# A change to a kernel

A Trainium2 kernel in Tile for eight cores. Each change is traced through the code before it is run; then its result is given, and at the end why.

## The inputs

From the reference program:

~~~python
kernel_name = 'mk_prb_d1_jaxref_r8_c9dc63'
_drawn_inputs = setup_float32
def setup_float32(seed: int=0):
    np.random.seed(seed)
    _w = jnp.asarray
    def _L0_attn_setup():
        import jax, jax.numpy as jnp
        import numpy as np
        HEADS = 16
        SCALE = 8.0
        EPS = 1e-12
        def _l2norm(t):
            n = jnp.sqrt(jnp.sum(t * t, axis=-1, keepdims=True))
            return t / jnp.maximum(n, EPS)
        key = jax.random.key(0)
        k0, k1, k2, k3, k4 = jax.random.split(key, 5)
        b, n, d = (1, 512, 128)
        w_scale = 1.0 / np.sqrt(d)
        return {'x': jax.random.normal(k0, (b, n, d), dtype=jnp.float32), 'Wq': jax.random.normal(k1, (d, d), dtype=jnp.float32) * w_scale, 'Wk': jax.random.normal(k2, (d, d), dtype=jnp.float32) * w_scale, 'Wv': jax.random.normal(k3, (d, d), dtype=jnp.float32) * w_scale, 'Wo': jax.random.normal(k4, (d, d), dtype=jnp.float32) * w_scale}
    _L0_attn_in = _L0_attn_setup()
    def _L0_ffn_setup():
        import jax, jax.numpy as jnp
        import numpy as np
        B, S, H, M, E, K = (4, 256, 128, 512, 8, 2)
        key = jax.random.key(0)
        ks = jax.random.split(key, 6)
        x = jax.random.normal(ks[0], (B, S, H), dtype=jnp.float32)
        Wr = jax.random.normal(ks[1], (E, H), dtype=jnp.float32) * (1.0 / np.sqrt(H))
        W1 = jax.random.normal(ks[2], (E, M, H), dtype=jnp.float32) * np.sqrt(2.0 / (H + M))
        b1 = jax.random.normal(ks[3], (E, M), dtype=jnp.float32) * 1e-06
        W2 = jax.random.normal(ks[4], (E, H, M), dtype=jnp.float32) * np.sqrt(2.0 / (H + M))
        b2 = jax.random.normal(ks[5], (E, H), dtype=jnp.float32) * 1e-06
        return {'x': x, 'Wr': Wr, 'W1': W1, 'b1': b1, 'W2': W2, 'b2': b2}
    _L0_ffn_in = _L0_ffn_setup()
    _d = {'L0_attn_x': _L0_attn_in['x'], 'L0_attn_Wq': _L0_attn_in['Wq'], 'L0_attn_Wk': _L0_attn_in['Wk'], 'L0_attn_Wv': _L0_attn_in['Wv'], 'L0_attn_Wo': _L0_attn_in['Wo'], 'L0_ffn_Wr': _L0_ffn_in['Wr'], 'L0_ffn_W1': _L0_ffn_in['W1'], 'L0_ffn_b1': _L0_ffn_in['b1'], 'L0_ffn_W2': _L0_ffn_in['W2'], 'L0_ffn_b2': _L0_ffn_in['b2']}
    _x0 = _d['L0_attn_x']
    _d['L0_attn_x'] = jax.random.normal(jax.random.fold_in(jax.random.key(0), 1), (16, 512, 128), dtype=_x0.dtype)
    del _x0
    return _d
def setup_float32(seed=0):
    import zlib
    import numpy as np
    out = dict(_drawn_inputs(seed))
    spreads = {}
    factors = {}
    for name, (base, spread) in spreads.items():
        noise = np.random.default_rng([zlib.crc32(name.encode()), seed]).standard_normal(out[name].shape)
        drawn = base * np.exp(spread * noise) if base else spread * noise
        out[name] = jnp.asarray(drawn.astype(out[name].dtype))
    for name, factor in factors.items():
        out[name] = (out[name] * factor).astype(out[name].dtype)
    return out
def setup_inputs():
    return {k: jnp.asarray(v).astype(jnp.bfloat16) for k, v in setup_float32(0).items()}
~~~

## The kernel

This version passes the check below. Parts that the changes do not touch are left out, as marked.

~~~python
import math
from concourse import mybir
import concourse.bass as bass
from concourse.masks import make_identity
BF = mybir.dt.bfloat16
F32 = mybir.dt.float32
U32 = mybir.dt.uint32
I32 = mybir.dt.int32
AF = mybir.ActivationFunctionType
ALU = mybir.AluOpType
AX = mybir.AxisListType
ET = mybir.EngineType
CORES = [list(range(8))]
CAP = 64
def input_shard_spec():
    return {"L0_attn_x": (("core_a", "core_b", "hbm"), None, None)}
def kernel(tc, ins, outs):
    nc = tc.nc
    x = ins["L0_attn_x"]
    W1, b1, W2, b2 = (ins["L0_ffn_" + n] for n in ("W1", "b1", "W2", "b2"))
    out = outs[0][:, :, :]
    with (
# ... lines 23 to 26 left out
        tc.psum_pool(name="pav", bufs=1) as pav,
        tc.psum_pool(name="pm", bufs=2) as pm,
        tc.manual_schedule(engines={ET.PE, ET.Activation, ET.DVE, ET.Pool}),
    ):
        def T(shape, dt, name):
            return cp.tile(shape, dt, name=name)
# ... lines 33 to 46 left out
        nc.sync.dma_start_transpose(xTf[:, :, 0:512], x[0])
        nc.scalar.dma_start(out=x_sb[:, 0:4], in_=xr[:, 0:4])
        nc.sync.dma_start(out=wqkv[:, 2], in_=ins["L0_attn_Wv"][:, :])
        nc.sync.dma_start(out=x_sb[:, 4:8], in_=xr[:, 4:8])
        nc.sync.dma_start_transpose(xTf[:, :, 512:1024], x[1])
        w1f = w1T[:].rearrange("p e c m -> p (e c m)").unsqueeze(1)
        w2f = w2T[:].rearrange("p c e h -> p c (e h)")
        W1r, W2r = W1.rearrange("e m h -> (e m) h"), W2.rearrange("e h m -> (e h) m")
        for i in range(2):
            nc.sync.dma_start_transpose(w1f[:, :, i * 2048:(i + 1) * 2048], W1r[i * 2048:(i + 1) * 2048])
            nc.sync.dma_start_transpose(w2f[:, :, i * 512:(i + 1) * 512], W2r[i * 512:(i + 1) * 512])
        nc.sync.dma_start(out=b1s[:], in_=b1[:, :])
        nc.sync.dma_start(out=wo[:], in_=ins["L0_attn_Wo"][:, :])
        nc.sync.dma_start(out=x2[:], in_=x.rearrange("b (t p k) d -> p (b t) (k d)", p=128, k=2))
        nc.gpsimd.dma_start(out=wr[:], in_=ins["L0_ffn_Wr"][:, :])
        eps = T([128, 1], F32, "eps")
        nc.gpsimd.memset(eps[:], 1e-5)
        ident = T([128, 128], BF, "ident")
        make_identity(nc, ident[:])
        msk = T([128, 16], F32, "msk")
        nc.gpsimd.memset(msk[:], 1.0)
        nc.gpsimd.affine_select(msk[:], msk[:], pattern=[[-8, 16]], compare_op=ALU.is_ge, fill=0.0, base=0, channel_multiplier=1)
        nc.gpsimd.affine_select(msk[:], msk[:], pattern=[[8, 16]], compare_op=ALU.is_ge, fill=0.0, base=7, channel_multiplier=-1)
        mskp = T([128, 16, 2], BF, "mskp")
        nc.gpsimd.tensor_copy(mskp[:], msk[:].unsqueeze(2).to_broadcast([128, 16, 2]))
        va = T([128, 8, 16, 9], BF, "va")
        for b in range(2):
            nc.gpsimd.memset(va[:, b * 4:b * 4 + 4, :, 8:9], 1.0)
        tri = T([128, 128], BF, "tri")
        nc.gpsimd.memset(tri[:], 1.0)
        nc.gpsimd.affine_select(tri[:], tri[:], pattern=[[1, 128]], compare_op=ALU.is_gt, fill=0.0, base=0, channel_multiplier=-1)
        trii = T([128, 128], BF, "trii")
        nc.gpsimd.memset(trii[:], 1.0)
        nc.gpsimd.affine_select(trii[:], trii[:], pattern=[[1, 128]], compare_op=ALU.is_ge, fill=0.0, base=0, channel_multiplier=-1)
        iota8 = T([128, 8], F32, "iota8")
        nc.gpsimd.iota(iota8[:], pattern=[[1, 8]], base=0, channel_multiplier=0, allow_small_or_imprecise_dtypes=True)
        ones1 = T([128, 1], F32, "ones1")
        nc.gpsimd.memset(ones1[:], 1.0)
        iotac = T([128, CAP], BF, "iotac")
        nc.gpsimd.iota(iotac[:], pattern=[[1, CAP]], base=1, channel_multiplier=0, allow_small_or_imprecise_dtypes=True)
        iota256 = T([128, 256], BF, "iota256")
        nc.gpsimd.iota(iota256[:], pattern=[[1, 2], [2, 128]], base=0, channel_multiplier=0, allow_small_or_imprecise_dtypes=True)
        inf = T([128, 8, 8, 2], BF, "inf")
        for par in range(2):
            nc.gpsimd.iota(inf[:, par::2, :, 0], pattern=[[0, 4], [0, 8]], base=128 * par, channel_multiplier=1, allow_small_or_imprecise_dtypes=True)
        rlog = T([128, 8], F32, "rlog")
        wall = T([128, 400], BF, "wall")
        st = T([128, 8, 6], F32, "st")
        mv = T([128, 8, 2], F32, "mv")
        stdx = T([128, 1], F32, "stdx")
        rstd = T([128, 8], F32, "rstd")
        fl = T([128, 8], F32, "fl")
        ss = T([128, 8, 32], F32, "ss")
        rin = T([128, 8, 32], F32, "rin")
        raw = T([128, 4, 384], F32, "raw")
        qx = T([128, 2, 16, 512], BF, "qx")
        qT = T([128, 2, 512], BF, "qT")
        kT = T([128, 2, 512], BF, "kT")
        b1T = T([128, 4, 8], F32, "b1T")
        cent = T([128, 128], BF, "cent")
        comb = T([128, 8, 2, 256], BF, "comb")
        y = T([128, 8, 4, 128], BF, "y")
        gx = T([64, 2, 64], BF, "gx")
        gT = T([128, 4, 2, 128], BF, "gT")
        sinf = T([128, 8, 4, 2], F32, "sinf")
        tokp = T([128, 8, 4, 2], BF, "tokp")
        xn = T([128, 8, 128], BF, "xn")
        disp = T([128, 8, 8, 2, CAP], BF, "disp")
        xs = T([128, 8, 8, CAP], BF, "xs")
        o = T([128, 8, 16, 8], BF, "o")
        gateb = T([128, 8, 8], BF, "gateb")
        own = [T([128, 256], BF, f"own{i}") for i in range(4)]
        acc3 = T([128, 256], F32, "acc3")
        oT3 = [T([128, 2, 128], BF, f"oT3{a}") for a in range(2)]
        every = [T([128, 8, 256], BF, f"every{i}") for i in range(4)]
        for par in range(2):
            nc.gpsimd.memset(disp[:, par::2, :, 1 - par], 0.0)
        nc.gpsimd.memset(b2s[:], 0.0)
        for t in range(8):
            nc.sync.dma_start(out=b2s[8 * t:8 * t + 8], in_=b2[:, :])
        def bnst(*ts):
            for t in ts:
                nc.vector.bn_stats(st[:, t], x_sb[:, t])
        def stats(R):
            for t in range(R.start, R.stop):
                nc.vector.bn_aggr(mv[:, t], st[:, t])
            nc.vector.tensor_scalar(fl[:, R], mv[:, R, 1], 1e-5, 1e-24, op0=ALU.add, op1=ALU.mult)
        def rstd_of(R):
            nc.scalar.activation(rlog[:, R], mv[:, R, 1], AF.Ln, bias=eps[:])
            nc.scalar.activation(rstd[:, R], rlog[:, R], AF.Exp, scale=-0.5)
        def floor(R):
            n = R.stop - R.start
            nc.vector.tensor_tensor(ss[:, R], ss[:, R], fl[:, R].unsqueeze(2).to_broadcast([128, n, 32]), op=ALU.max)
        def masks(b, hs, half=None):
            if half == 0 and len(hs) == 1:
                nc.vector.tensor_scalar(qx[:, b, hs[0], 0:256], qT[:, b, 0:256], msk[:, hs[0]:hs[0] + 1], None, op0=ALU.mult)
                return
            if half is None:
                for h in hs:
                    nc.vector.tensor_scalar(qx[:, b, h], qT[:, b], msk[:, h:h + 1], None, op0=ALU.mult)
                return
            C, n, h0 = slice(half * 256, half * 256 + 256), len(hs), hs[0]
            nc.vector.tensor_tensor(
                qx[:, b, h0:h0 + n, C].rearrange("p h (i k) -> p h i k", k=2),
                qT[:, b, C].rearrange("p (i k) -> p i k", k=2).unsqueeze(1).to_broadcast([128, n, 128, 2]),
                mskp[:, h0:h0 + n].unsqueeze(2).to_broadcast([128, n, 128, 2]), op=ALU.mult)
        wrf = T([8, 128], F32, "wrf")
        wrm = T([8, 1], F32, "wrm")
        wrh = T([8, 2, 128], BF, "wrh")
        def router_w():
            nc.vector.tensor_reduce(wrm[:], wr[:], op=ALU.add, axis=AX.X)
            nc.vector.tensor_scalar(wrm[:], wrm[:], 1.0 / 128.0, None, op0=ALU.mult)
            nc.vector.tensor_scalar(wrf[:], wr[:], wrm[:], None, op0=ALU.subtract)
            nc.vector.tensor_copy(wrh[:, 0], wrf[:])
            nc.vector.tensor_tensor(wrh[:, 1], wrf[:], wrh[:, 0], op=ALU.subtract)
        def router_wT():
            pwr = pm.tile([128, 2, 8], BF, name="pwr", tag="m")
            for i in range(2):
                nc.tensor.transpose(pwr[:, i], wrh[:, i], ident[0:8, 0:8])
            nc.vector.tensor_copy(wall[:, 384:400], pwr[:].rearrange("p a e -> p (a e)"))
        def xn_some(*ts):
            for t in ts:
                nc.gpsimd.tensor_scalar(xn[:, t], x_sb[:, t], mv[:, t, 0:1], rstd[:, t:t + 1], op0=ALU.subtract, op1=ALU.mult)
        def warm(pool, tag, n):
            wt = pool.tile([128, 512], F32, name="wt", tag=tag)
            for _ in range(n):
                nc.tensor.matmul(wt[:], lhsT=xT[:, 0], rhs=xT[:, 0:4].rearrange("p t i -> p (t i)"), start=True, stop=True)
        nc.scalar.preload_act_table_set("natural_log_exp_and_others")
        nc.vector.tensor_scalar(cent[:], ident[:], -1.0 / 128.0, None, op0=ALU.add)
        wf = wqkv[:].rearrange("p a f -> p (a f)")
        pw = pm.tile([128, 256], F32, name="pw", tag="m")
        nc.tensor.matmul(pw[:], lhsT=cent[:], rhs=wf[:, 0:256], start=True, stop=True)
        nc.scalar.copy(wall[:, 0:256], pw[:])
        router_w()
        bnst(0, 1)
        stats(slice(0, 2))
        prs = [pu.tile([128, 2, 256], F32, name="pr", tag="u"), pav.tile([128, 2, 256], F32, name="pr1", tag="av0")]
        sqs = []
        for i in range(2):
            for j in range(2):
                nc.tensor.matmul(prs[i][:, j], lhsT=xT[:, i * 2 + j], rhs=wall[:, 0:256], start=True, stop=True)
            sqs.append(wp.tile([128, 2, 256], F32, name="sq"))
            nc.scalar.activation(sqs[i][:], prs[i][:], AF.Square)
        pwv = pm.tile([128, 128], F32, name="pwv", tag="m")
        nc.tensor.matmul(pwv[:], lhsT=cent[:], rhs=wf[:, 256:384], start=True, stop=True)
        warm(pu, "u", 5)
        nrm = T([128, 4, 32], F32, "nrm")
        def qk_norm(i):
            R = slice(2 * i, 2 * i + 2)
            nc.vector.tensor_reduce(ss[:, R], sqs[i][:].rearrange("p t (h d) -> p t h d", d=8), op=ALU.add, axis=AX.X)
        def qk_rsqrt(i):
            R = slice(2 * i, 2 * i + 2)
            nc.scalar.activation(nrm[:, R], ss[:, R], AF.Ln, scale=2.0 ** 40)
            nc.scalar.activation(rin[:, R], nrm[:, R], AF.Exp, bias=20 * math.log(2.0), scale=-0.5)
# ... lines 201 to 207 left out
        pv = pav.tile([128, 4, 128], F32, name="pv", tag="av1")
        for t in range(4):
            nc.tensor.matmul(pv[:, t], lhsT=xT[:, t], rhs=wall[:, 256:384], start=True, stop=True)
        qk = wp.tile([128, 4, 256], BF, name="qk")
        def qk_half(i):
            for t in (2 * i, 2 * i + 1):
                nc.vector.tensor_tensor(
                    qk[:, t].rearrange("p (h d) -> p h d", d=8),
                    prs[i][:, t % 2].rearrange("p (h d) -> p h d", d=8),
                    rin[:, t].unsqueeze(2).to_broadcast([128, 32, 8]), op=ALU.mult)
        def qk_xpose(i, k_eng):
            pk = pm.tile([128, 2, 128], BF, name="pk", tag="m")
            pqq = pm.tile([128, 2, 128], BF, name="pqq", tag="m")
            for j in range(2):
                nc.tensor.transpose(pqq[:, j], qk[:, 2 * i + j, 0:128], ident[:])
                nc.tensor.transpose(pk[:, j], qk[:, 2 * i + j, 128:256], ident[:])
            C = slice(i * 256, i * 256 + 256)
            nc.vector.tensor_copy(qT[:, 0, C], pqq[:].rearrange("p t i -> p (t i)"))
            k_eng(kT[:, 0, C], pk[:].rearrange("p t i -> p (t i)"))
        def va_copy(*ts):
            for t in ts:
                nc.scalar.activation(va[:, t, :, 0:8], pv[:, t].rearrange("p (h d) -> p h d", d=8), AF.Copy, scale=rstd[:, t:t + 1])
# ... lines 230 to 235 left out
        for h in range(4):
            masks(0, [h], 0)
        va_copy(2, 3)
        xn_some(0, 1, 2, 3)
        def qk_late():
            qk_half(1)
        def qk_late_x():
            qk_xpose(1, nc.vector.tensor_copy)
        def units():
            dg = lambda h0, a: [(h0 + k, it, it) for k in range(4) for it in (a, a + 1)]
            f1 = lambda h0: [(h0 + k, 1, 0) for k in range(8)]
            f2 = [(h, 2, jt) for h in range(16) for jt in (0, 1)]
            f3 = [(h, 3, jt) for h in range(16) for jt in (0, 1, 2)]
            d = lambda h0, it: [(h0 + k, it, it) for k in range(8)]
            c8 = lambda f: [f[i:i + 8] for i in range(0, len(f), 8)]
            y2, y3 = c8(f2), c8(f3)
            return [dg(0, 0), dg(4, 0), f1(0), dg(8, 0), dg(12, 0), f1(8),
                    y2[0], y2[1], d(0, 2), y2[2], d(8, 2), y2[3],
                    y3[0], d(0, 3), y3[1], y3[2], d(8, 3), y3[3], y3[4], y3[5]]
        def qk_exp(b, unit):
            u = pu.tile([128, 8, 128], F32, name="u", tag="u")
            for n, (h, it, jt) in enumerate(unit):
                nc.tensor.matmul(u[:, n], lhsT=kT[:, b, jt * 128:(jt + 1) * 128], rhs=qx[:, b, h, it * 128:(it + 1) * 128], start=True, stop=True)
            E = ep.tile([128, 8, 128], BF, name="E")
            nc.scalar.activation(E[:], u[:], AF.Exp, bias=-8.0, scale=8.0)
            if unit[0][1] == unit[0][2] and not (b == 1 and US.index(unit) in DVE_DIAG):
                nc.gpsimd.affine_select(E[:], E[:], pattern=[[0, 8], [1, 128]], compare_op=ALU.is_ge, fill=0.0, base=0, channel_multiplier=-1)
            return E
        def bank(b, g):
            if (b, g) not in live:
                live[b, g] = pav.tile([128, (288, 144, 208)[g]], F32, name=f"avt{g}", tag=f"av{g % 2}")
                return live[b, g], True
            return live[b, g], False
        def av(b, un, E):
            g = 0 if un < 6 else 1 if un < 12 else 2
            for n, (h, it, jt) in enumerate(US[un]):
                a, new = bank(b, g)
                c = (it * 16 if g == 0 else 0) * 9 + h * 9
                nc.tensor.matmul(a[:, c:c + 9], lhsT=E[:, n], rhs=va[:, b * 4 + jt, h], start=new, stop=(un in (5, 11, 19) and n == 7))
        US = units()
        live = {}
        DVE_DIAG = (3, 4, 8, 10)
        def attn_loop(b, bg, first=None, tail=()):
            Es = {0: first or qk_exp(b, US[0])}
            if first is None:
                masks(0, range(4, 8), 0)
            for n in range(20):
                if n + 1 < 20:
# ... lines 284 to 294 left out
        def attn_norm(b, g):
            its = ((0, 1), (2,), (3,))[g]
            n = len(its)
            a = live[b, g][:, 0:144 * n].rearrange("p (t h d) -> p t h d", t=n, h=16)
            rs = wp.tile([128, 2, 16], F32, name="rs")
            nc.vector.reciprocal(rs[:, 0:n], a[:, :, :, 8])
            for k, it in enumerate(its):
                nc.vector.tensor_tensor(o[:, b * 4 + it], a[:, k, :, 0:8], rs[:, k].unsqueeze(2).to_broadcast([128, 16, 8]), op=ALU.mult)
        sq1 = T([128, 4, 256], F32, "sq1")
        qk1 = T([128, 4, 256], BF, "qk1")
        def proj1(t):
            pr = pav.tile([128, 384], F32, name="prb", tag="av1")
            nc.tensor.matmul(pr[:], lhsT=xT[:, 4 + t], rhs=wall[:, 0:384], start=True, stop=True)
            nc.scalar.copy(raw[:, t], pr[:])
            nc.gpsimd.tensor_tensor(sq1[:, t], raw[:, t, 0:256], raw[:, t, 0:256], op=ALU.mult)
        def b1_reduce(i):
            R = slice(4 + 2 * i, 6 + 2 * i)
            nc.vector.tensor_reduce(ss[:, R], sq1[:, 2 * i:2 * i + 2].rearrange("p t (h d) -> p t h d", d=8), op=ALU.add, axis=AX.X)
            if i == 1:
                floor(slice(4, 8))
        def newton():
            s, r = ss[:, 4:8], rin[:, 4:8]
            h, t1 = (wp.tile([128, 4, 32], F32, name=n) for n in ("nh", "nt"))
            nc.vector.tensor_scalar(r.bitcast(U32), s.bitcast(U32), 1, None, op0=ALU.logical_shift_right)
            nc.vector.tensor_scalar(r.bitcast(U32), r.bitcast(U32), -1.0, float(0x5F3759DF), op0=ALU.mult, op1=ALU.add)
            for _ in range(2):
                nc.vector.tensor_tensor(t1[:], r, r, op=ALU.mult)
                nc.vector.scalar_tensor_tensor(h[:], s, -0.5, t1[:], op0=ALU.mult, op1=ALU.mult)
                nc.vector.scalar_tensor_tensor(r, h[:], 1.5, r, op0=ALU.add, op1=ALU.mult)
        def b1_scale():
            for t in range(4):
                nc.gpsimd.tensor_tensor(qk1[:, t].rearrange("p (h d) -> p h d", d=8), raw[:, t, 0:256].rearrange("p (h d) -> p h d", d=8),
                                        rin[:, 4 + t].unsqueeze(2).to_broadcast([128, 32, 8]), op=ALU.mult)
        def b1_v():
            for t in range(4):
                nc.gpsimd.tensor_scalar(va[:, 4 + t, :, 0:8], raw[:, t, 256:384].rearrange("p (h d) -> p h d", d=8), rstd[:, 4 + t:5 + t], None, op0=ALU.mult)
        qks = {}
        def b1_xpose(i, *ts):
            if i not in qks:
                qks[i] = pav.tile([128, 4, 128], BF, name=f"pqk{i}", tag=f"av{i}")
            for t in ts:
                nc.tensor.transpose(qks[i][:, t], qk1[:, t, i * 128:i * 128 + 128], ident[:])
            if 3 in ts:
                nc.vector.tensor_copy((qT, kT)[i][:, 1], qks[i][:].rearrange("p t i -> p (t i)"))
# ... lines 339 to 346 left out
        def router_logits():
            pl = pm.tile([128, 8, 8], F32, name="pl", tag="m")
            for t in range(8):
                for k in range(2):
                    nc.tensor.matmul(pl[:, t], lhsT=xT[:, t], rhs=wall[:, 384 + 8 * k:392 + 8 * k], start=(k == 0), stop=(k == 1))
            nc.vector.tensor_copy(lg[:], pl[:])
        def router_top():
            for t in range(8):
                nc.vector.max(mx[:, t], lg[:, t])
        def router_top2():
            for t in range(8):
                nc.vector.max_index(ix[:, t], mx[:, t], lg[:, t])
            nc.vector.tensor_copy(ixf[:], ix[:, :, 0:2])
            nc.vector.tensor_tensor(gw[:, 1], mx[:, :, 1], mx[:, :, 0], op=ALU.subtract)
            for k in range(2):
                nc.vector.tensor_tensor(ohs[k][:], iota8[:].unsqueeze(1).to_broadcast([128, 8, 8]), ixf[:, :, k:k + 1].to_broadcast([128, 8, 8]), op=ALU.is_equal)
            nc.vector.tensor_tensor(ohb[:], ohs[0][:], ohs[1][:], op=ALU.add)
        pps = []
        def router_pos():
            pps.append(pm.tile([128, 8, 8], F32, name="ppos", tag="m"))
            nc.tensor.matmul(pps[0][:].rearrange("p t e -> p (t e)"), lhsT=tri[:], rhs=ohb[:].rearrange("p t e -> p (t e)"), start=True, stop=True)
            for k in range(2):
                nc.vector.scalar_tensor_tensor(pos1[:, :, :, k], pps[0][:], 1.0, ohb[:], op0=ALU.add, op1=ALU.mult)
        def router_exp():
            nc.vector.tensor_tensor(gw[:, 1], gw[:, 1], rstd[:], op=ALU.mult)
            nc.scalar.activation(gw[:, 1], gw[:, 1], AF.Exp)
        def router_gate():
            nc.vector.tensor_scalar(gw[:, 0], gw[:, 1], 1.0, None, op0=ALU.add)
            nc.vector.reciprocal(gw[:, 0], gw[:, 0])
            nc.vector.tensor_tensor(gw[:, 1], gw[:, 1], gw[:, 0], op=ALU.mult)
            idx_pos()
            for k in range(2):
                nc.gpsimd.tensor_tensor(ohs[k][:], ohs[k][:], gw[:, k].unsqueeze(2).to_broadcast([128, 8, 8]), op=ALU.mult)
            nc.gpsimd.tensor_tensor(gateb[:], ohs[0][:], ohs[1][:], op=ALU.add)
            nc.gpsimd.tensor_copy(inf[:, :, :, 1], gateb[:])
        pds = {}
        def disp_build(t):
            nc.vector.tensor_tensor(disp[:, t, :, t % 2].rearrange("p e (c k) -> p e c k", k=2), iotac[:].rearrange("p (c k) -> p c k", k=2).unsqueeze(1).to_broadcast([128, 8, CAP // 2, 2]),
                                    pos1[:, t].unsqueeze(2).to_broadcast([128, 8, CAP // 2, 2]), op=ALU.is_equal)
        def disp_mm(t):
            pds[t] = pm.tile([128, 8, CAP], F32, name="pd", tag="m")
            nc.tensor.matmul(pds[t][:], lhsT=xn[:, t], rhs=disp[:, t, :, t % 2], start=True, stop=True)
        def disp_evac(t, copy=nc.vector.tensor_copy):
            copy(xs[:, :, t], pds.pop(t)[:])
        def info(*ts):
            a, new = bank(0, 2)
            pi = a[:, 144:208].rearrange("p (e t k) -> p e t k", e=8, t=4)
            for t in ts:
                for e in range(8):
                    nc.tensor.matmul(pi[:, e, t // 2], lhsT=disp[:, t, e].rearrange("p k c -> p (k c)"), rhs=inf[:, t, e], start=(new and t == ts[0] and e == 0), stop=False)
        def info_evac():
            pi = live[0, 2][:, 144:208].rearrange("p (e t k) -> p e t k", e=8, t=4)
            nc.vector.tensor_copy(sinf[:], pi)
            nc.vector.tensor_copy(tokp[:], pi[:, :, :, 0:1].to_broadcast([128, 8, 4, 2]))
        def b1_bias():
            pb = pm.tile([128, 4, 8], BF, name="pb", tag="m")
            for c in range(4):
                nc.tensor.transpose(pb[:, c], b1s[:, c * 128:(c + 1) * 128], ident[0:8, 0:8])
            nc.vector.tensor_copy(b1T[:], pb[:])
        def gate_T():
            pg = pm.tile([64, 128], BF, name="pg", tag="m")
            nc.tensor.transpose(pg[:], gateb[:].rearrange("p t e -> p (t e)"), ident[:])
            nc.vector.tensor_copy(gx[:].rearrange("r k q -> r q k"), pg[:].rearrange("r (q k) -> r q k", k=2))
            for k in range(2):
                for a in range(2):
                    nc.gpsimd.tensor_tensor(gT[0:64, :, k, a * 64:a * 64 + 64], gx[:, k].unsqueeze(1).to_broadcast([64, 4, 64]),
                                            msk[0:64, a:8:2].unsqueeze(2).to_broadcast([64, 4, 64]), op=ALU.mult)
        def comb_build(tp, h):
            E = slice(4 * h, 4 * h + 4)
            nc.vector.tensor_tensor(
                comb[:, E, tp // 2].rearrange("p e (c k) -> p e c k", k=2),
                iota256[:].rearrange("p (c k) -> p c k", k=2).unsqueeze(1).to_broadcast([128, 4, 128, 2]),
                tokp[:, E, tp].unsqueeze(2).to_broadcast([128, 4, 128, 2]), op=ALU.is_equal)
        hbs, pys = {}, {}
        def up(e, cc):
            if cc == 0:
                hbs[e] = wp.tile([128, 4, 512], BF, name="hb", bufs=3)
            u = pu.tile([128, 2, 512], F32, name="u2", tag="u")
            for ci in range(2):
                nc.tensor.matmul(u[:, ci], lhsT=w1T[:, e, cc * 2 + ci], rhs=xs[:, e].rearrange("p t c -> p (t c)"), start=True, stop=True)
            for ci in range(2):
                c = cc * 2 + ci
                nc.scalar.activation(hbs[e][:, c], u[:, ci], AF.Gelu, bias=b1T[:, c, e:e + 1])
        def down(e, half):
            if half == 0:
                pys[e] = pm.tile([128, 4, 128], F32, name="py", tag="m")
            for tp in (2 * half, 2 * half + 1):
                for c in range(4):
                    nc.tensor.matmul(pys[e][:, tp], lhsT=hbs[e][:, c, tp * 128:(tp + 1) * 128], rhs=w2T[:, c, e], start=(c == 0), stop=(c == 3))
            if half == 1:
                nc.vector.tensor_tensor(y[:, e], pys[e][:], sinf[:, e, :, 1:2].to_broadcast([128, 4, 128]), op=ALU.mult)
                y_store(e)
        oTs, pfs = {}, {}
        def o_xpose(g, pool, tag):
            po = pool.tile([128, 2, 128], BF, name="po", tag=tag)
            for i in range(2):
                nc.tensor.transpose(po[:, i], o[:, 2 * g + i].rearrange("p h d -> p (h d)"), ident[:])
            oTs[g] = wp.tile([128, 2, 128], BF, name="oT")
            for k in range(2):
                nc.vector.tensor_copy(oTs[g][:, k].rearrange("f (a q) -> f a q", a=2), po[:].rearrange("f a (q k) -> f a q k", k=2)[:, :, :, k])
        def combine(g, lo, hi):
            if lo == 0:
                pfs[g] = pm.tile([128, 2, 128], F32, name="pf", tag="m")
            es = range(8) if g in (0, 3) else ()
            mms = [(k, e) for k in range(2) for e in (None, *es)]
            for n, (k, e) in list(enumerate(mms))[lo:hi]:
                l, r = (gT[:, g, k], b2s[:]) if e is None else (comb[:, e, g // 2, k * 128:(k + 1) * 128], y[:, e, g])
                nc.tensor.matmul(pfs[g][:, k], lhsT=l, rhs=r, start=(n == 0), stop=False)
        def o_xpose_half(a):
            po = pav.tile([128, 128], BF, name="po3", tag="av1")
            nc.tensor.transpose(po[:], o[:, 6 + a].rearrange("p h d -> p (h d)"), ident[:])
            nc.vector.tensor_copy(oT3[a][:, :, a * 64:a * 64 + 64], po[:].rearrange("f (q k) -> f k q", k=2))
        def finish_half(a):
            H = slice(a * 64, a * 64 + 64)
            if a == 1:
                pfs[3] = pm.tile([128, 2, 128], F32, name="pf", tag="m")
            for k in range(2):
                nc.tensor.matmul(pfs[3][:, k], lhsT=oT3[a][:, k], rhs=wo[:], start=(a == 1), stop=(a == 1 or k == 1))
            base = x2[:, 3] if a == 0 else acc3[:]
            nc.vector.tensor_tensor(own[3][H], pfs[3][H].rearrange("p k d -> p (k d)"), base[H], op=ALU.add)
            if a == 0:
                L = slice(64, 128)
# ... lines 469 to 473 left out
        def finish(g):
            for k in range(2):
                nc.tensor.matmul(pfs[g][:, k], lhsT=oTs[g][:, k], rhs=wo[:], start=False, stop=(k == 1))
            if g in (1, 2):
                ysum_of(g)
            nc.vector.tensor_tensor(own[g][:], pfs[g][:].rearrange("p k d -> p (k d)"), ysum[g - 1][:] if g in (1, 2) else x2[:, g], op=ALU.add)
            cc.remote_dma_broadcast_einops(every[g][:], own[g][:], remote_sem=cc.sems[g], repeat="R p f -> S p R f")
            cc.wait_inc(cc.sems[g], 16, acquire=[every[g][:]])
            nc.sync.dma_start(out=out.rearrange("(r b) (t p k) d -> b t p r (k d)", b=2, p=128, k=2)[g // 2][g % 2], in_=every[g][:])
        P = lambda f, *a: (lambda: f(*a))
# ... lines 484 to 491 left out
        def idx_pos():
            for k in range(2):
                nc.gpsimd.tensor_tensor(pk8[:, k], ohs[k][:, 2:6], pos1[:, 2:6, :, 0], op=ALU.mult)
        def idx_perm():
            nc.gpsimd.memset(perm[:], 0.0)
            for a in range(2):
                for k in range(2):
                    nc.gpsimd.tensor_copy(perm[:, a, k, 64 * a:64 * a + 64], ident[:].rearrange("p (q k) -> p q k", k=2)[:, :, k])
        def idx_parts():
            G = nc.gpsimd
# ... lines 502 to 507 left out
            for g in range(2):
                G.tensor_scalar(phi[:, :, 2 * g:2 * g + 2], ixf[:, 2 + 2 * g:4 + 2 * g].rearrange("p t k -> p k t"), 2.0, g - 16.0, op0=ALU.mult, op1=ALU.add)
            G.tensor_tensor(phi[:], phi[:], pok[:], op=ALU.mult)
            v = lambda x: x[:].rearrange("p k (g a) -> p a g k", a=2)
            for a in range(2):
                G.tensor_scalar(il[:, a, :, :, 0], v(phi)[:, a], 16.0, None, op0=ALU.add)
                G.tensor_tensor(il[:, a, :, :, 1], v(psl)[:, a], v(pok)[:, a], op=ALU.mult)
        def idx_mm():
            px = pm.tile([128, 2, 2, 2, 2], F32, name="px", tag="m")
            for k in range(2):
                for a in range(2):
                    nc.tensor.matmul(px[:, k].rearrange("p g w h -> p (g w h)"), lhsT=perm[:, a, k], rhs=il[:, a].rearrange("p g w h -> p (g w h)"), start=(a == 0), stop=(a == 1))
            pxs = wp.tile([128, 2, 2, 2, 2], F32, name="pxs")
            nc.vector.tensor_copy(pxs[:], px[:])
            nc.vector.scalar_tensor_tensor(idx[:], pxs[:, :, :, :, 0], 128.0, pxs[:, :, :, :, 1], op0=ALU.mult, op1=ALU.add)
        def y_store(e):
            nc.sync.dma_start(out=yd[e * 256:e * 256 + 256, :].rearrange("(g s) d -> s g d", g=2), in_=y[:, e, 1:3])
        def fetch(g, k):
            for w in range(2):
                nc.gpsimd.indirect_dma_start(out=yg[:, g - 1, w, k], out_offset=None, in_=yd[:, :], in_offset=bass.IndirectOffsetOnAxis(ap=idx[:, k, g - 1, w:w + 1], axis=0))
        def ysum_of(g):
            s = ysum[g - 1]
            nc.vector.tensor_tensor(s[:], yg[:, g - 1, 0].rearrange("p k d -> p (k d)"), yg[:, g - 1, 1].rearrange("p k d -> p (k d)"), op=ALU.add)
            nc.vector.tensor_tensor(s[:], s[:], x2[:, g], op=ALU.add)
        chk = T([128, 8, 32], F32, "chk")
        cnt = T([128, 2], F32, "cnt")
        flag = T([1, 3], I32, "flag")
        def guard_sq():
            for _ in range(2):
                nc.gpsimd.tensor_tensor(chk[:], (ss, chk)[_][:], rin[:], op=ALU.mult)
        def guard():
            nc.vector.tensor_reduce(cnt[:, 1:2], pos1[:, :, :, 0], op=ALU.max, axis=AX.XY)
            nc.vector.tensor_scalar(chk[:], chk[:], 1.05, None, op0=ALU.is_le)
            nc.vector.tensor_scalar(cnt[:, 1:2], cnt[:, 1:2], CAP + 0.5, 256.0, op0=ALU.is_le, op1=ALU.mult)
            nc.vector.tensor_reduce(cnt[:, 0:1], chk[:], op=ALU.add, axis=AX.XY)
        def guard_sum():
            pc = pm.tile([1, 2], F32, name="pc", tag="m")
            nc.tensor.matmul(pc[:], lhsT=ones1[:], rhs=cnt[:], start=True, stop=True)
            nc.vector.tensor_scalar(flag[:, 1:3], pc[:], 256.0 * 128.0 - 0.5, None, op0=ALU.is_lt)
            nc.vector.tensor_reduce(cnt[0:1, 0:1], pc[:], op=ALU.min, axis=AX.X)
            nc.vector.tensor_scalar(flag[:, 0:1], cnt[0:1, 0:1], 256.0 * 128.0 - 0.5, None, op0=ALU.is_lt)
        fw = T([128, 2048], F32, "fw")
        fcn = T([128, 3], F32, "fcn")
        fgate = T([128, 8, 8], F32, "fgate")
        fyc = T([128, 16], F32, "fyc")
        fo = T([128, 4, 128], BF, "fo")
        fb1 = T([128, 512], BF, "fb1")
        nc.sync.dma_start(out=yd[2048:2049, :], in_=b2s[64:65, :])
        kd, vd = (tc.dram_tile([512, 128], BF, name=n) for n in ("kd", "vd"))
        zd = tc.dram_tile([1024, 128], F32, name="zd")
        gp = nc.gpsimd
        qxb = qx[:].rearrange("p b h i -> p (b h i)")
        qxf = qxb.bitcast(F32)
        dsb = disp[:].rearrange("p t e k c -> p (t e k c)")
        dsf = dsb.bitcast(F32)
        rawf = raw[:].rearrange("p t d -> p (t d)")
        za = rawf[:, 0:1024].rearrange("p (t d) -> p t d", t=8)
        oacc, rsum = rawf[:, 1024:1152], rawf[:, 1152:1168]
        fx = sq1[:].rearrange("p t d -> p (t d)").rearrange("p (g d) -> p g d", g=4)
        def tt(out, a, b, op):
            gp.tensor_tensor(out, a, b, op=op)
        def tree_sum(prod, n, out):
            while n > 2:
                n //= 2
                tt(prod[:, :, 0:n], prod[:, :, 0:n], prod[:, :, n:2 * n], ALU.add)
            tt(out, prod[:, :, 0], prod[:, :, 1], ALU.add)
        def tmax(a, b, u, v):
            tt(u, a, b, ALU.subtract)
            gp.tensor_scalar(v, u, 0.0, None, op0=ALU.is_lt)
            gp.tensor_scalar(u, u, 0.0, None, op0=ALU.is_ge)
            tt(v, v, b, ALU.mult)
            tt(u, u, a, ALU.mult)
            tt(a, u, v, ALU.add)
        def bcast_rows(dram2d):
            return dram2d.rearrange("a b -> (a b)").unsqueeze(0).to_broadcast([128, dram2d.shape[0] * dram2d.shape[1]])
        def true_max():
            KEYS = 32
            fwb = fw[:].bitcast(BF)
            for b in range(2):
# ... lines 587 to 590 left out
                for it in range(4):
# ... lines 592 to 596 left out
                    for c in range(n // KEYS):
                        R = slice(c * KEYS, c * KEYS + KEYS)
# ... lines 599 to 626 left out
                    for c in range(n // KEYS):
                        R = slice(c * KEYS, c * KEYS + KEYS)
# ... lines 629 to 646 left out
        def over_capacity():
            A = (0.0705230784, 0.0422820123, 0.0092705272, 0.0001520143, 0.0002765672, 0.0000430638)
            gp.tensor_scalar(fgate[:], pos1[:, :, :, 0], CAP + 0.5, None, op0=ALU.is_ge)
            tt(fgate[:], fgate[:], gateb[:], ALU.mult)
            h3 = fw[:].rearrange("p (t m) -> p t m", t=4)
            z, p, a, r = (qxf[:, i * 2048:i * 2048 + 2048] for i in range(4))
            for e in range(8):
                gp.dma_start(out=fb1[:], in_=bcast_rows(b1[e:e + 1, :]))
                for b in range(2):
# ... lines 656 to 664 left out
                    tt(a, a, r, ALU.add)
                    gp.tensor_scalar(z, a, math.sqrt(0.5), 10.0, op0=ALU.mult, op1=ALU.min)
                    gp.tensor_scalar(p, z, A[5], None, op0=ALU.mult)
                    for i in (4, 3, 2, 1, 0):
                        gp.tensor_scalar(p, p, A[i], None, op0=ALU.add)
                        tt(p, p, z, ALU.mult)
                    gp.tensor_scalar(p, p, 1.0, None, op0=ALU.add)
                    tt(p, p, fcn[:, 2:3].to_broadcast([128, 2048]), ALU.pow)
                    tt(a, a, p, ALU.mult)
                    gp.tensor_scalar(a, a, 0.5, None, op0=ALU.mult)
                    tt(fw[:], r, a, ALU.subtract)
                    pr = qxf.rearrange("p (h m) -> p h m", m=512)
                    for h0 in range(0, 128, 16):
                        gp.dma_start(out=dsb, in_=bcast_rows(W2[e, h0:h0 + 16, :]))
                        for t in range(4):
                            tt(pr, dsb.rearrange("p (h m) -> p h m", m=512), h3[:, t].unsqueeze(1).to_broadcast([128, 16, 512]), ALU.mult)
                            tree_sum(pr, 512, fyc[:])
                            gp.tensor_scalar(fyc[:], fyc[:], fgate[:, 4 * b + t, e:e + 1], None, op0=ALU.mult)
                            tt(za[:, 4 * b + t, h0:h0 + 16], za[:, 4 * b + t, h0:h0 + 16], fyc[:], ALU.add)
        POOL = (ET.Pool,)
        regs = []
        def guard_load():
            regs.append(nc.values_load(flag[0:1, 0:1], engines=POOL, min_val=0, max_val=1))
        def guarded():
            with tc.If(regs[0]):
                gp.memset(za, 0.0)
                for i, c in enumerate((math.e, -1.0, -16.0)):
                    gp.memset(fcn[:, i:i + 1], c)
                with tc.If(nc.values_load(flag[0:1, 1:2], engines=POOL, min_val=0, max_val=1)):
                    true_max()
                with tc.If(nc.values_load(flag[0:1, 2:3], engines=POOL, min_val=0, max_val=1)):
                    over_capacity()
                gp.dma_start(out=zd[:, :].rearrange("(t p) d -> p t d", p=128), in_=za)
                gp.dma_start(out=fx, in_=zd[:, :].rearrange("(g p k) d -> p g (k d)", p=128, k=2))
                tt(x2[:], x2[:], fx, ALU.add)
        def stats1():
            bnst(4, 5, 6, 7)
            stats(slice(4, 8))
        def zeros():
            nc.gpsimd.memset(gT[:], 0.0)
            for a in range(2):
                nc.gpsimd.memset(oT3[a][:], 0.0)
        bg0 = {
            0: [P(masks, 0, range(8, 12), 0), qk_late, router_wT],
            1: [P(masks, 0, range(12, 16), 0), router_logits, P(proj1, 0)],
            2: [qk_late_x, P(masks, 0, range(0, 4), 1), P(proj1, 1)],
            3: [P(masks, 0, range(4, 8), 1), router_top, P(proj1, 2)],
            4: [router_top2, P(proj1, 3)],
            5: [stats1],
            6: [P(masks, 0, range(8, 12), 1)],
            7: [router_pos, P(masks, 0, range(12, 16), 1), P(rstd_of, slice(4, 8)), P(xn_some, 4)],
            8: [P(disp_build, 0), router_exp, P(disp_build, 1), P(xn_some, 5)],
            9: [P(disp_mm, 0), P(disp_build, 2), router_gate],
            10: [P(disp_mm, 1), P(disp_evac, 0), P(disp_build, 3), P(xn_some, 6)],
            11: [P(disp_mm, 2), P(disp_evac, 1), P(disp_build, 4), P(xn_some, 7)],
            12: [P(disp_mm, 3), P(disp_evac, 2), P(disp_build, 5)],
            13: [P(disp_mm, 4), P(disp_evac, 3), P(attn_norm, 0, 0), P(disp_build, 6), b1_v],
            14: [P(disp_mm, 5), P(disp_evac, 4), P(disp_build, 7)],
            15: [P(disp_mm, 6), P(disp_evac, 5), zeros, idx_perm],
            16: [P(disp_mm, 7), P(disp_evac, 6), b1_bias, P(b1_reduce, 0)],
            17: [P(disp_evac, 7), P(b1_reduce, 1), P(info, 0)],
            18: [newton, P(info, 1), P(attn_norm, 0, 1)],
            19: [guard_sq, b1_scale, P(info, 2, 3)],
        }
        attn_loop(0, bg0, tail=([P(up, 0, 0)], [P(up, 0, 1), P(info, 4, 5, 6, 7)]))
        info_evac()
        guard()
        attn_norm(0, 2)
        for k in range(4):
            nc.vector.tensor_copy(every[k][:, 0, 0:1], (o[:, 3, 15, 7:8], o[:, 3, 15, 7:8], w1T[:, 7, 3, 127:128], w2T[:, 3, 7, 127:128])[k])
        mid = {
            (1, 1): [guard_sum, guard_load, guarded, idx_parts],
            (2, 0): [gate_T, P(comb_build, 0, 0)],
            (3, 0): [P(comb_build, 0, 1)],
            (4, 0): [P(b1_xpose, 0, 0, 1)],
            (4, 1): [P(b1_xpose, 0, 2, 3), P(masks, 1, range(0, 2))],
            (5, 0): [P(b1_xpose, 1, 0, 1)],
            (5, 1): [P(b1_xpose, 1, 2, 3), P(masks, 1, range(2, 6))],
            (6, 0): [idx_mm],
            (6, 1): [P(masks, 1, range(6, 10))],
            (7, 1): [P(masks, 1, range(10, 14))],
        }
        for e in range(1, 8):
            for c2 in range(2):
                up(e, c2)
                down(e - 1, c2)
                for f in mid.get((e, c2), ()):
                    f()
        first1 = qk_exp(1, US[0])
        down(7, 0)
        down(7, 1)
        with tc.collective(replica_groups=CORES, shared_outs=[t[:] for t in every], sems=5) as cc:
            bg1 = {
                0: [P(o_xpose, 0, pm, "m"), P(masks, 1, range(14, 16))],
                1: [P(combine, 0, 0, 4), P(fetch, 1, 0), P(fetch, 1, 1)],
                2: [P(comb_build, 3, 0), P(combine, 0, 4, 8), P(fetch, 2, 0), P(fetch, 2, 1)],
                3: [P(combine, 0, 8, 13)],
                4: [P(comb_build, 3, 1), P(combine, 0, 13, 18)],
                5: [P(finish, 0), P(o_xpose, 1, pm, "m")],
                6: [P(combine, 3, 0, 3)],
                7: [P(combine, 3, 3, 6)],
                8: [P(attn_norm, 1, 0), P(combine, 3, 6, 9)],
                9: [P(combine, 3, 9, 10)],
                10: [P(o_xpose, 2, pm, "m"), P(combine, 3, 10, 12)],
                11: [P(combine, 1, 0, 2), P(finish, 1)],
                12: [P(combine, 3, 12, 15)],
                13: [P(combine, 2, 0, 2), P(finish, 2)],
                14: [P(attn_norm, 1, 1), P(combine, 3, 15, 18)],
                15: [P(o_xpose_half, 0)],
                16: [P(finish_half, 0)],
            }
            attn_loop(1, bg1, first=first1)
            attn_norm(1, 2)
            o_xpose_half(1)
            finish_half(1)
~~~

## The check

Each version is built for the chip and then run in the instruction-level simulator with its race detector on. The run must end, and the outputs must be finite and agree with the reference within bounds. A version can fail by a data race, a semaphore race, a deadlock, NaN or inf, wrong values, a read of memory that it has not written, or a refusal by the build. The simulator fills memory that was never written with NaN and refuses most reads of bytes that still belong to an earlier tile. Tile gives a tile its slot at its first write; tiles of one tag take their slots in the order in which the code first writes them, while other ready work may be reordered; a deadlock over slots is found when the kernel is built. The race detector takes semaphore waits and drains, with what follows from them, as order. Queue order serves between TensorE's matmuls and transposes, except in the row-tile case below; on another engine it does not order a compute instruction's write after an earlier compute instruction's read, whatever the distance. It also counts as data races, when nothing orders them, two engines on one PSUM bank and 32-partition quadrant, reads included; two matmuls from different row tiles of one tiling mode into one bank and quadrant; and two Pool instructions in which different Q7 cores both read or both write the same 16 partitions, the cores being counted from each operand's start partition. A wait on an engine's compute instruction covers its earlier compute instructions. Most reads of SBUF or PSUM bytes last written under another tensor's name are refused, padding included.

## Change 1, to the kernel above

~~~diff
--- before.py
+++ after.py
@@ -80,7 +80,7 @@
         nc.gpsimd.affine_select(trii[:], trii[:], pattern=[[1, 128]], compare_op=ALU.is_ge, fill=0.0, base=0, channel_multiplier=-1)
         iota8 = T([128, 8], F32, "iota8")
         nc.gpsimd.iota(iota8[:], pattern=[[1, 8]], base=0, channel_multiplier=0, allow_small_or_imprecise_dtypes=True)
-        ones1 = T([128, 1], F32, "ones1")
+        ones1 = T([128, 128], F32, "ones1")
         nc.gpsimd.memset(ones1[:], 1.0)
         iotac = T([128, CAP], BF, "iotac")
         nc.gpsimd.iota(iotac[:], pattern=[[1, CAP]], base=1, channel_multiplier=0, allow_small_or_imprecise_dtypes=True)
@@ -114,7 +114,8 @@
         disp = T([128, 8, 8, 2, CAP], BF, "disp")
         xs = T([128, 8, 8, CAP], BF, "xs")
         o = T([128, 8, 16, 8], BF, "o")
-        gateb = T([128, 8, 8], BF, "gateb")
+        gatep = T([128, 16, 8], BF, "gatep")
+        gateb = gatep[:, 0:8]
         own = [T([128, 256], BF, f"own{i}") for i in range(4)]
         acc3 = T([128, 256], F32, "acc3")
         oT3 = [T([128, 2, 128], BF, f"oT3{a}") for a in range(2)]
@@ -404,9 +405,9 @@
                 nc.tensor.transpose(pb[:, c], b1s[:, c * 128:(c + 1) * 128], ident[0:8, 0:8])
             nc.vector.tensor_copy(b1T[:], pb[:])
         def gate_T():
-            pg = pm.tile([64, 128], BF, name="pg", tag="m")
-            nc.tensor.transpose(pg[:], gateb[:].rearrange("p t e -> p (t e)"), ident[:])
-            nc.vector.tensor_copy(gx[:].rearrange("r k q -> r q k"), pg[:].rearrange("r (q k) -> r q k", k=2))
+            pg = pm.tile([128, 128], BF, name="pg", tag="m")
+            nc.tensor.transpose(pg[:], gatep[:].rearrange("p t e -> p (t e)"), ident[:])
+            nc.vector.tensor_copy(gx[:].rearrange("r k q -> r q k"), pg[0:64].rearrange("r (q k) -> r q k", k=2))
             for k in range(2):
                 for a in range(2):
                     nc.gpsimd.tensor_tensor(gT[0:64, :, k, a * 64:a * 64 + 64], gx[:, k].unsqueeze(1).to_broadcast([64, 4, 64]),
@@ -541,10 +542,10 @@
             nc.vector.tensor_scalar(cnt[:, 1:2], cnt[:, 1:2], CAP + 0.5, 256.0, op0=ALU.is_le, op1=ALU.mult)
             nc.vector.tensor_reduce(cnt[:, 0:1], chk[:], op=ALU.add, axis=AX.XY)
         def guard_sum():
-            pc = pm.tile([1, 2], F32, name="pc", tag="m")
+            pc = pm.tile([128, 2], F32, name="pc", tag="m")
             nc.tensor.matmul(pc[:], lhsT=ones1[:], rhs=cnt[:], start=True, stop=True)
-            nc.vector.tensor_scalar(flag[:, 1:3], pc[:], 256.0 * 128.0 - 0.5, None, op0=ALU.is_lt)
-            nc.vector.tensor_reduce(cnt[0:1, 0:1], pc[:], op=ALU.min, axis=AX.X)
+            nc.vector.tensor_scalar(flag[:, 1:3], pc[0:1], 256.0 * 128.0 - 0.5, None, op0=ALU.is_lt)
+            nc.vector.tensor_reduce(cnt[0:1, 0:1], pc[0:1], op=ALU.min, axis=AX.X)
             nc.vector.tensor_scalar(flag[:, 0:1], cnt[0:1, 0:1], 256.0 * 128.0 - 0.5, None, op0=ALU.is_lt)
         fw = T([128, 2048], F32, "fw")
         fcn = T([128, 3], F32, "fcn")
@@ -702,6 +703,7 @@
             stats(slice(4, 8))
         def zeros():
             nc.gpsimd.memset(gT[:], 0.0)
+            nc.gpsimd.memset(gatep[:, 8:16], 0.0)
             for a in range(2):
                 nc.gpsimd.memset(oT3[a][:], 0.0)
         bg0 = {
@@ -711,17 +713,17 @@
             3: [P(masks, 0, range(4, 8), 1), router_top, P(proj1, 2)],
             4: [router_top2, P(proj1, 3)],
             5: [stats1],
-            6: [P(masks, 0, range(8, 12), 1)],
+            6: [b1_bias, P(masks, 0, range(8, 12), 1)],
             7: [router_pos, P(masks, 0, range(12, 16), 1), P(rstd_of, slice(4, 8)), P(xn_some, 4)],
-            8: [P(disp_build, 0), router_exp, P(disp_build, 1), P(xn_some, 5)],
+            8: [P(attn_norm, 0, 0), P(disp_build, 0), router_exp, P(disp_build, 1), P(xn_some, 5)],
             9: [P(disp_mm, 0), P(disp_build, 2), router_gate],
             10: [P(disp_mm, 1), P(disp_evac, 0), P(disp_build, 3), P(xn_some, 6)],
             11: [P(disp_mm, 2), P(disp_evac, 1), P(disp_build, 4), P(xn_some, 7)],
             12: [P(disp_mm, 3), P(disp_evac, 2), P(disp_build, 5)],
-            13: [P(disp_mm, 4), P(disp_evac, 3), P(attn_norm, 0, 0), P(disp_build, 6), b1_v],
+            13: [P(disp_mm, 4), P(disp_evac, 3), P(disp_build, 6), b1_v],
             14: [P(disp_mm, 5), P(disp_evac, 4), P(disp_build, 7)],
             15: [P(disp_mm, 6), P(disp_evac, 5), zeros, idx_perm],
-            16: [P(disp_mm, 7), P(disp_evac, 6), b1_bias, P(b1_reduce, 0)],
+            16: [P(disp_mm, 7), P(disp_evac, 6), P(b1_reduce, 0)],
             17: [P(disp_evac, 7), P(b1_reduce, 1), P(info, 0)],
             18: [newton, P(info, 1), P(attn_norm, 0, 1)],
             19: [guard_sq, b1_scale, P(info, 2, 3)],
~~~

### Trace

1. The diff, hunk by hunk.
 - `ones1` grows from [128,1] to [128,128] F32.
 - `gateb` becomes a view `gatep[:, 0:8]` of a [128,16,8] BF tile.
 - `gate_T` transposes all 128 columns of `gatep` into a [128,128] `pg` (tag "m") and copies out `pg[0:64]`.
 - `guard_sum` makes `pc` [128,2] (tag "m") and reads `pc[0:1]` twice.
 - `zeros` gains a Pool memset of `gatep[:, 8:16]`.
 - In `bg0`, `b1_bias` moves from 16 to 6, so `pb` (tag "m") is created earlier. `attn_norm(0, 0)` moves from 13 to 8; it reads the tag "av0" bank and writes `rs` and `o[:, 0:2]`.

2. `ones1`. `nc.gpsimd.memset(ones1[:], 1.0)` covers the whole tile, so all 128 columns are written. The matmul is `lhsT=ones1[:]` (K=128, M=128) with `rhs=cnt[:]` (K=128, N=2) and a [128,2] output: two fp32 columns, 8 bytes in one bank. Every output row holds the column sums of `cnt`. Row 0 equals what M=1 gave: at most 256·128 = 32768 per column, exact in fp32, against a threshold of 32767.5. The [1,2] output to `flag[:, 1:3]` has input `pc[0:1]` of [1,2], and the min reduces [1,2] to [1,1]. Each has one PSUM input on VectorE, which is allowed. Is `cnt` fully written first? `guard` writes column 1, then column 0, and runs before `mid`'s (1,1). `cnt[0:1, 0:1]` is rewritten after the matmul read it, but that write consumes `pc`, which the matmul produced, so the order follows from the data.

3. Space. `ones1` adds 480 bytes per partition and `gatep` 128. The total cannot be formed from the printed lines and the growth is small. In PSUM, tag "m" already holds `pd` at [128, 8, 64] F32, which is 2048 bytes; `pg` takes 256 bytes and `pc` 8, so the slot stays one bank.

4. Does indexing `gateb` as a view work? `gateb[:]` is now a slice of an access pattern rather than of a tile. The code already indexes such views: `za[:, 4 * b + t, h0:h0 + 16]` with `za` cut from `rawf`, and `v(phi)[:, a]`. Shapes stay [128,8,8] in `tensor_tensor(gateb[:], ohs[0][:], ohs[1][:])`, in the copy to `inf[:, :, :, 1]` and in `tt(fgate[:], fgate[:], gateb[:], ALU.mult)`. The view is strided only in the sense that a row is 128 elements; the first 64 are contiguous.

5. Is all of `gatep` written before the wide transpose? Columns 0..63 come from `router_gate` at bg0 9, columns 64..127 from `zeros` at 15. `gate_T` runs in `mid` (2,0), after the whole of `attn_loop(0, ...)`. Both writes bear the name `gatep`, so no padding or other tile's bytes are read. The two Pool writes touch disjoint columns, both from partition 0, so each Q7 core stays on its own 16 partitions. Tile adds the Pool-to-PE wait for both.

6. The transpose. Input [128 partitions, 128 columns] bf16, `ident[:]` [128,128], output [128,128] bf16: the dtype is unchanged, as a transpose writes it, and the count of 128 is even with unit step, so the paired slots land on aligned words, as the Trainium skill's PSUM page asks. Output row r = t·8+e for r < 64 is the old result; rows 64..127 are zeros and unread. The copy takes `pg[0:64]` rearranged to r,q,k = 64,64,2, and `gx` viewed as r,q,k is the same. The `gT` products read only `gx` and `msk[0:64]`, and the upper half of `gT` is still zeroed by `zeros`.

7. `b1_bias` at 6. The sequence of tag "m" tiles in bg0 with two slots: `pwr` (0), `pl` (1), `pk` and `pqq` (2), now `pb` (6), `ppos` (7), `pd` 0 (9), `pd` 1 (10). Within `qk_xpose` the transposes into both `pk` and `pqq` are followed by their copies, so each slot is released by an instruction written before `pb`. `pb` is evacuated in the same function. `ppos` takes the other slot and is read twice in `router_pos`; `pd` 0 follows `pb`'s copy. Middle: `pd` 4 at 13 takes the slot of `pd` 2, evacuated at 12. Last: `pd` 7 at 16 takes that of `pd` 5, evacuated at 15. Nothing waits on a later release.

8. Could `b1_bias` read `b1s` too soon? `b1s` is loaded by `nc.sync.dma_start(out=b1s[:], in_=b1[:, :])` in the prologue; the PE waits on its semaphore, and that sync-queue load depends on no later compute shown. The result `b1T` is first used by `up(0, 0)` in the tail, after 6. A possible stall on PE is time only.

9. `attn_norm(0, 0)` at 8. It needs `av(0, 5, ...)` written before it, since that unit closes group 0 (`g = 0 if un < 6`). The lag between a unit and its `av` lies in `attn_loop`, left out in part. For batch 1 the same function runs `attn_norm, 1, 0` at index 8 and `attn_norm, 1, 1` at 14, with units 0..5 and 6..11 closing identically. If the lag does not depend on `b`, index 8 comes after `av` 5 for batch 0 as well. The printed lines show no difference in it beyond `first` and `tail`, though the unseen lines stay unjudged.

10. Slots after that move. `avt0` sits in tag "av0"; the next "av0" user is group 2 of batch 0 at unit 12 (or `info`). Its predecessor is now released at 8 rather than 13, earlier than its first write. Group 1 is in "av1", so PE writes to it while DVE reads "av0" are in a different bank. `live[0, 0]` still names the tile at 8, provided `av` 0 has run.

11. Other effects of the same move. `rs` is a `wp` tile written and used inside the function; its next users are `attn_norm(0, 1)` at 18 and later, in order. `o[:, 0]` and `o[:, 1]` have no reader before `o_xpose(0)` in `bg1`. On DVE, the wait for `av` 5 precedes `disp_build(0)`; `av` 5 needs E tiles from ACT and Pool and masks issued at 0 and 1, none of them behind this wait. No cycle forms.

12. Weighing: no fault was found in the widened operands, whose extra bytes are written under their own names, and the values read are unchanged. The riskiest access is the read of `live[0, 0]` at 8; `8: [P(attn_norm, 1, 0), ...` in `bg1` supports it, subject to the unseen loop body. The riskiest new bytes are `gatep[:, 8:16]`, closed by the memset in `zeros`. The forecast is a pass, with the remaining doubt on the lag.

Verdict before the run: it passes the check (chance of passing: 88 in 100).

### Result

The version passed the check.

## Why change 1 passed

A near version deadlocked:

~~~text
concourse.bass_interp.DeadlockException: Deadlock detected!
Tile avt2_760 (needed by I-761, InstMatmult from kernel.py::275) is waiting for a slot of tag 'av0' of pool 'pav' (bufs=1); all of that tag's slots are held by avt0_429.
If the tiles on a line above must be live at the same time, raise bufs= for their tag or give some of them another tag.
Core 0, ins I-762, InstMatmult from kernel.py::275 deadlocked waiting for instruction I-761, InstMatmult from kernel.py::275 to start in instruction I-762
Core 0, ins I-763, InstMatmult from kernel.py::275 deadlocked waiting for instruction I-762, InstMatmult from kernel.py::275 to start in instruction I-763
[cut]
~~~

From that version to this one:

~~~diff
--- before.py
+++ after.py
@@ -716,5 +716,5 @@
             6: [b1_bias, P(masks, 0, range(8, 12), 1)],
             7: [router_pos, P(masks, 0, range(12, 16), 1), P(rstd_of, slice(4, 8)), P(xn_some, 4)],
-            8: [P(disp_build, 0), router_exp, P(disp_build, 1), P(xn_some, 5)],
+            8: [P(attn_norm, 0, 0), P(disp_build, 0), router_exp, P(disp_build, 1), P(xn_some, 5)],
             9: [P(disp_mm, 0), P(disp_build, 2), router_gate],
             10: [P(disp_mm, 1), P(disp_evac, 0), P(disp_build, 3), P(xn_some, 6)],
@@ -736,5 +736,4 @@
             nc.vector.tensor_copy(every[k][:, 0, 0:1], (o[:, 3, 15, 7:8], o[:, 3, 15, 7:8], w1T[:, 7, 3, 127:128], w2T[:, 3, 7, 127:128])[k])
         mid = {
-            (1, 0): [P(attn_norm, 0, 0)],
             (1, 1): [guard_sum, guard_load, guarded, idx_parts],
             (2, 0): [gate_T, P(comb_build, 0, 0)],
~~~

The place most easily broken is the single slot of tag "av0" in pool `pav` (`bufs=1`). For batch 0, group 0's accumulator `avt0` holds it until `attn_norm(0, 0)` has read it. Group 2's `avt2` has the same tag, because `tag=f"av{g % 2}"` gives 0 for both. `bank(0, 2)` is first written inside `attn_loop(0, ...)`, by `av` from unit 12 on or by `info` from `bg0` 17.

The passing version keeps the read of `avt0` ahead of that with `8: [P(attn_norm, 0, 0), ...`; the version before the change had it at 13. Moving it earlier is sound only if `av` of unit 5 has been written by then; the loop's lag is partly left out, and the pass shows that it has.

The near version put the call at `(1, 0)` of `mid`, which runs after `attn_loop(0, ...)` has written `avt2`. The message names that pair: `avt2_760` waits for a slot of tag 'av0' "held by avt0_429". The last read of `avt0` stood behind the matmuls that needed its slot, so the build found a cycle. The deciding rules are that a tile takes its slot at its first write, as stated in the check and shown by the message, and that `tc.manual_schedule` makes each listed engine issue its instructions in the order written, so the read could not be moved ahead of the work that waits for those matmuls.

The widened operands are also whole: the memset in `zeros` writes `gatep[:, 8:16]`, and `ones1[:]` is filled entirely.

On a chip. No chip run of this version is shown, and a pass in the simulator leaves that open.

The trace in hindsight. The forecast was right. Steps 9 and 10 decided it: the read of `avt0` falls after `av` of unit 5 and before the first write of `avt2`. Step 10 has the near version's slot pair, and its "released at 8 rather than 13" is correct.

Step 7 holds in "`pd` 0 follows `pb`'s copy". `qk_xpose` first writes `pqq` and then `pk`, so over two slots `pb` takes the slot of `pqq`, `ppos` that of `pk`, and `pd` 0 that of `pb`, after its copy.



Step 9 rested on the partly left-out `attn_loop` and said so; the pass settles that lag.

To carry over. When a call that reads a PSUM accumulator is moved, find the next tile of the same tag in a pool with `bufs=1`: the call must come after the accumulator's last matmul, and where `tc.manual_schedule` fixes the engines' order it must not stand behind work that waits for that next tile's first write or for what is queued behind it.
